# Slot-release, window-ready and index-ring signalling of the gather and aggregate loop, with a new pacing of the root-product rounds

A Trainium2 kernel in raw Bass, reviewed for correctness before it was run.

## The reference

~~~python
import numpy as np
import jax
import jax.numpy as jnp
def _softmax(x, axis=-1):
    return jax.nn.softmax(x, axis=axis)
def _gelu(x):
    return jax.nn.gelu(x, approximate=True)
def _silu(x):
    return jax.nn.silu(x)
def _sigmoid(x):
    return jax.nn.sigmoid(x)
def _layernorm(x, axis=-1, eps=1e-05):
    m = jnp.mean(x, axis=axis, keepdims=True)
    v = jnp.var(x, axis=axis, keepdims=True)
    return (x - m) / jnp.sqrt(v + eps)
def _scatter_add(tgt, idx, src, axis=0):
    return tgt.at[idx].add(src)
def _segment_sum(src, seg, n):
    return jax.ops.segment_sum(src, seg, n)
kernel_name = 'mk_gnn_resnorm_d2_gnn_r8_68098b'
def setup_inputs(seed: int=0):
    np.random.seed(seed)
    _w = jnp.asarray
    def _rec_inputs():
        import jax
        import jax.numpy as jnp
        _gk = jax.random.key(seed)
        x = -8.776e-05 + 1 * jax.random.normal(jax.random.fold_in(_gk, 1), (6250, 512), jnp.float32)
        src = jax.random.randint(jax.random.fold_in(_gk, 2), (100000,), 0, 6250, jnp.int32)
        dst = jnp.minimum((6250 * jax.random.uniform(jax.random.fold_in(_gk, 3), (100000,)) ** 2.0).astype(jnp.int32), 49999)
        _o = jnp.argsort(dst, stable=True)
        src = src[_o]
        dst = dst[_o]
        return (x, src, dst)
    x, src, dst = _rec_inputs()
    def _L0_gnn_setup():
        import jax, jax.numpy as jnp
        import numpy as np
        def _gcn_conv(x, edge_index, W, b):
            N = x.shape[0]
            loops = jnp.arange(N, dtype=edge_index.dtype)
            src = jnp.concatenate([edge_index[0], loops])
            dst = jnp.concatenate([edge_index[1], loops])
            deg = jax.ops.segment_sum(jnp.ones_like(dst, dtype=x.dtype), dst, num_segments=N)
            dinv = jnp.where(deg > 0, jax.lax.rsqrt(deg), 0.0)
            norm = dinv[src] * dinv[dst]
            xw = x @ W
            msgs = norm[:, None] * xw[src]
            out = jax.ops.segment_sum(msgs, dst, num_segments=N)
            return out + b
        key = jax.random.key(seed)
        ks = jax.random.split(key, 8)
        N, E = (1250, 20000)
        IN, OUT, TC = (512, 512, 256)
        x = jax.random.normal(ks[0], (N, IN), dtype=jnp.float32)
        t_emb = jax.random.normal(ks[1], (TC,), dtype=jnp.float32)
        edge_index = jax.random.randint(ks[2], (2, E), 0, N, dtype=jnp.int64)
        W = jax.random.normal(ks[3], (IN, OUT), dtype=jnp.float32) / np.sqrt(IN)
        b = jnp.zeros((OUT,), dtype=jnp.float32)
        Wt = jax.random.normal(ks[4], (TC, OUT), dtype=jnp.float32) / np.sqrt(TC)
        bt = jnp.zeros((OUT,), dtype=jnp.float32)
        return {'x': x, 't_emb': t_emb, 'edge_index': edge_index, 'W': W, 'b': b, 'Wt': Wt, 'bt': bt}
    _L0_gnn_all = _L0_gnn_setup()
    _L0_gnn_in = {k: v for k, v in _L0_gnn_all.items() if k in ('t_emb', 'W', 'b', 'Wt', 'bt')}
    del _L0_gnn_all
    def _L1_gnn_setup():
        import jax, jax.numpy as jnp
        import numpy as np
        N_NODES = 6250
        N_EDGES = 100000
        D_IN = 512
        D_OUT = 512
        def sage_conv(x, src, dst, Wl, Wr, b, num_nodes):
            msg = x[src]
            summed = jax.ops.segment_sum(msg, dst, num_segments=num_nodes)
            cnt = jax.ops.segment_sum(jnp.ones((src.shape[0],), dtype=x.dtype), dst, num_segments=num_nodes)
            mean = summed / jnp.maximum(cnt, 1.0)[:, None]
            return mean @ Wl.T + x @ Wr.T + b
        key = jax.random.key(seed)
        ks = jax.random.split(key, 8)
        s = 1.0 / np.sqrt(D_IN)
        x = jax.random.normal(ks[0], (N_NODES, D_IN), dtype=jnp.float32)
        edge_index = jax.random.randint(ks[1], (2, N_EDGES), 0, N_NODES, dtype=jnp.int64)
        Wl1 = jax.random.normal(ks[2], (D_OUT, D_IN), dtype=jnp.float32) * s
        Wr1 = jax.random.normal(ks[3], (D_OUT, D_IN), dtype=jnp.float32) * s
        b1 = jnp.zeros((D_OUT,), dtype=jnp.float32)
        Wl2 = jax.random.normal(ks[4], (D_IN, D_OUT), dtype=jnp.float32) * s
        Wr2 = jax.random.normal(ks[5], (D_IN, D_OUT), dtype=jnp.float32) * s
        b2 = jnp.zeros((D_IN,), dtype=jnp.float32)
        return {'x': x, 'edge_index': edge_index, 'Wl1': Wl1, 'Wr1': Wr1, 'b1': b1, 'Wl2': Wl2, 'Wr2': Wr2, 'b2': b2}
    _L1_gnn_all = _L1_gnn_setup()
    _L1_gnn_in = {k: v for k, v in _L1_gnn_all.items() if k in ('Wl1', 'Wr1', 'b1', 'Wl2', 'Wr2', 'b2')}
    del _L1_gnn_all
    return {'x': x, 'src': src, 'dst': dst, 'L0_gnn_t_emb': _L0_gnn_in['t_emb'], 'L0_gnn_W': _L0_gnn_in['W'], 'L0_gnn_b': _L0_gnn_in['b'], 'L0_gnn_Wt': _L0_gnn_in['Wt'], 'L0_gnn_bt': _L0_gnn_in['bt'], 'L1_gnn_Wl1': _L1_gnn_in['Wl1'], 'L1_gnn_Wr1': _L1_gnn_in['Wr1'], 'L1_gnn_b1': _L1_gnn_in['b1'], 'L1_gnn_Wl2': _L1_gnn_in['Wl2'], 'L1_gnn_Wr2': _L1_gnn_in['Wr2'], 'L1_gnn_b2': _L1_gnn_in['b2']}
def reference(x, src, dst, L0_gnn_t_emb, L0_gnn_W, L0_gnn_b, L0_gnn_Wt, L0_gnn_bt, L1_gnn_Wl1, L1_gnn_Wr1, L1_gnn_b1, L1_gnn_Wl2, L1_gnn_Wr2, L1_gnn_b2):
    import jax
    import jax.numpy as jnp
    def _L0_gnn_ref(x, t_emb, edge_index, W, b, Wt, bt):
        import jax, jax.numpy as jnp
        import numpy as np
        def _gcn_conv(x, edge_index, W, b):
            N = x.shape[0]
            loops = jnp.arange(N, dtype=edge_index.dtype)
            src = jnp.concatenate([edge_index[0], loops])
            dst = jnp.concatenate([edge_index[1], loops])
            deg = jax.ops.segment_sum(jnp.ones_like(dst, dtype=x.dtype), dst, num_segments=N)
            dinv = jnp.where(deg > 0, jax.lax.rsqrt(deg), 0.0)
            norm = dinv[src] * dinv[dst]
            xw = x @ W
            msgs = norm[:, None] * xw[src]
            out = jax.ops.segment_sum(msgs, dst, num_segments=N)
            return out + b
        h = _gcn_conv(x, edge_index, W, b)
        time_emb = t_emb @ Wt + bt
        return h + time_emb
    def _L1_gnn_ref(x, edge_index, Wl1, Wr1, b1, Wl2, Wr2, b2):
        import jax, jax.numpy as jnp
        import numpy as np
        N_NODES = 6250
        N_EDGES = 100000
        D_IN = 512
        D_OUT = 512
        def sage_conv(x, src, dst, Wl, Wr, b, num_nodes):
            msg = x[src]
            summed = jax.ops.segment_sum(msg, dst, num_segments=num_nodes)
            cnt = jax.ops.segment_sum(jnp.ones((src.shape[0],), dtype=x.dtype), dst, num_segments=num_nodes)
            mean = summed / jnp.maximum(cnt, 1.0)[:, None]
            return mean @ Wl.T + x @ Wr.T + b
        src, dst = (edge_index[0], edge_index[1])
        n = x.shape[0]
        h = sage_conv(x, src, dst, Wl1, Wr1, b1, n)
        h = jax.nn.relu(h)
        return sage_conv(h, src, dst, Wl2, Wr2, b2, n)
    edge_index = jnp.stack([src, dst])
    x = _layernorm(x + _L0_gnn_ref(x, L0_gnn_t_emb, edge_index, L0_gnn_W, L0_gnn_b, L0_gnn_Wt, L0_gnn_bt), axis=-1)
    x = _layernorm(x + _L1_gnn_ref(x, edge_index, L1_gnn_Wl1, L1_gnn_Wr1, L1_gnn_b1, L1_gnn_Wl2, L1_gnn_Wr2, L1_gnn_b2), axis=-1)
    return x
_drawn_inputs = setup_inputs
def setup_inputs(seed=0):
    import zlib
    import numpy as np
    out = dict(_drawn_inputs(seed))
    spreads = {'L0_gnn_b': (0.0, 0.1),
     'L0_gnn_bt': (0.0, 0.1),
     'L1_gnn_b1': (0.0, 0.1),
     'L1_gnn_b2': (0.0, 0.1)}
    factors = {}
    for name, (base, spread) in spreads.items():
        noise = np.random.default_rng([zlib.crc32(name.encode()), seed]).standard_normal(out[name].shape)
        drawn = base * np.exp(spread * noise) if base else spread * noise
        out[name] = jnp.asarray(drawn.astype(out[name].dtype))
    for name, factor in factors.items():
        out[name] = (out[name] * factor).astype(out[name].dtype)
    return out
~~~

## The kernel before

This version passed the check below.

Parts that the change does not touch are left out, as marked.

~~~python
import concourse.bass as bass
from concourse import mybir
from contextlib import ExitStack
def gnn_resnorm(nc, x, src, dst, t_emb, w0, b0, wt, bt, wl1t, wr1t, b1, wl2t, wr2t, b2, out):
    fp32, bf16 = mybir.dt.float32, mybir.dt.bfloat16
    i32, i16 = mybir.dt.int32, mybir.dt.int16
    ALU, ACT = mybir.AluOpType, mybir.ActivationFunctionType
    N, D = x.shape
    E = src.shape[0]
    P = 128
    T = -(-N // P)
    TAIL = N - (T - 1) * P
    KD = D // P
    KE = t_emb.shape[0] // P
    EPS = 1e-5
    H = P // 2
    WT = 2 * T
    WIN_BITS = 127
    assert WT + 1 <= WIN_BITS
    CH = 2
    GROUP = CH * P
    SLOTS = 10
    HR = 5
    REAL = -(-E // GROUP)
    NG = REAL + 1
    NBLK = REAL // SLOTS
    TAIL_GROUP = NBLK * SLOTS
    assert REAL == TAIL_GROUP + 1 and NBLK % 2 == 1
    NC = NG * CH
    QC = 7
    CQ = NC // QC
    NW = TAIL_GROUP // HR
    SB = -(-NG // P)
    PR = 2
    SORT_GAP = 6500
    HID = 2
    LAG = 3
    FIN_AT, DEV_AT, NORM_AT = 3, 4, 6
    NL = 3
    EC = -(-E // P)
    TWOS = [(t, min(2, T // 7 - t % (T // 7))) for t in range(T) if t % (T // 7) % 2 == 0]
    PAIRS = len(TWOS) // 7
    assert len(TWOS) == 7 * PAIRS
    HB = 34
    EPAD = NG * GROUP
    NB, BT = 7, T // 7
    assert EC % HB == 0 and NB * BT == T and EC // HB % 2 == 1
    assert CQ * QC == NC and CQ <= P and EPAD > P * EC
    ctx = ExitStack()
    with ctx:
        def sb(name, shape, dt, scope=ctx):
            return scope.enter_context(nc.sbuf_tensor(name, shape, dt))
        def pb(name, shape, dt):
            return ctx.enter_context(nc.psum_tensor(name, shape, dt))
        def sem(name):
            return ctx.enter_context(nc.semaphore(name))
        src_rows = nc.dram_tensor("src_rows", [NG, GROUP], i32, kind="Internal").ap()
        dst_rows = nc.dram_tensor("dst_rows", [NG, GROUP], i32, kind="Internal").ap()
        table0 = nc.dram_tensor("table0", [T * P, D], fp32, kind="Internal").ap()
        rows32 = [nc.dram_tensor(f"rows32_{n}", [(T + 3) * P, D], fp32, kind="Internal").ap() for n in range(1, NL)]
        tables = [table0] + rows32
        X = sb("X", [P, T, D], fp32)
# ... lines 63 to 106 left out
        stage = sb("stage", [P, 2, BT, D], fp32, mid)
        cnt = sb("cnt", [P, T], fp32, mid)
        n_w = sb("n_w", [P, T, 2], fp32, mid)
        end_w = sb("end_w", [P, WT], fp32, mid)
        grp_f = sb("grp_f", [P, 2, WT], fp32, mid)
        grp_i = sb("grp_i", [P, 2, WT], i32, mid)
        grp_s = sb("grp_s", [P, 2, WT], i32, mid)
        end_g = sb("end_g", [P, WT], fp32, mid)
        iota_w = sb("iota_w", [P, WT + 1], fp32, mid)
        iota_s = sb("iota_s", [P, SB], fp32, mid)
        pick = sb("pick", [P, SB + 2, WT], fp32, mid)
        ended_s = sb("ended_s", [P, SB], fp32, mid)
        ended_h = sb("ended_h", [P, 1], fp32, mid)
        ended_t = sb("ended_t", [P, 1], fp32, mid)
        rooted_w = sb("rooted_w", [P, 2], fp32, mid)
        half_last = sb("half_last", [P, 1], fp32, mid)
        src_nat = sb("src_nat", [P, QC, P], i32, mid)
        drow_nat = sb("drow_nat", [P, QC, P], i32, mid)
        src_f = sb("src_f", [P, QC, P], fp32, mid)
        drow_f = sb("drow_f", [P, QC, P], fp32, mid)
        late_wt = sb("late_wt", [P, KE, D], fp32, mid)
        tcol = sb("tcol", [P, KE, 2], fp32, mid)
        bin_row = sb("bin_row", [P, D], fp32, mid)
        mid.close()
        oh = sb("oh", [P, SLOTS, CH, H], fp32)
        oh_next = sb("oh_next", [P, CH, H], fp32)
        W = sb("W", [P, 2, KD, D], fp32)
        selfbuf = sb("selfbuf", [P, D], fp32)
# ... lines 135 to 170 left out
            out_stored ended_ps ended_copied base_ps rel_made b_loaded end_copied b2_added slot_claimed x_tail_zero""".split()
        names += """order_read order_ps order_known sort_loaded sort_consts sort_oh_made sort_ranked sort_placed
            sort_counted sort_scattered sort_taken sort_read sort_made sort_done""".split()
        S = {n: sem(n) for n in names}
        slot_full = [sem(f"slot_full{n}") for n in range(SLOTS)]
        slot_read = [sem(f"slot_read{n}") for n in range(SLOTS)]
        block = ctx.enter_context(nc.Block())
        X2 = X[:, :, :].rearrange("p t d -> p (t d)")
        def tile_of_x(t1):
            return X2[:, bass.ds(t1 * D - D, D)]
        def fills(n, L):
            return L * (NBLK + (n == 0))
        def own_loads(L):
            return (0, 0, T + 2, 2 * T + 5)[L]
        def column(per_node, t1):
            return per_node[:, bass.ds(t1 - 1, 1)]
        def product(L, t1):
            return prod_ps[:, bass.ds(((t1 + T * L) % PR) * D, D)]
        def hidden(t1):
            return hbuf[:, :, :].rearrange("p b d -> p (b d)")[:, bass.ds((t1 % HID) * D, D)]
        def ended_before(which, g, groups):
            return nc.values_load_multi_w_load_instructions(
                ended[0:1, bass.ds(g, groups + 1)], engines=[which], min_val=0, max_val=WT,
                skip_runtime_bounds_check_because="a count of the windows, made by a sum of as many comparisons")[1]
        def halves_before(which, b):
            return nc.values_load_multi_w_load_instructions(
                halves[0:1, bass.ds(b * (SLOTS // HR), SLOTS // HR + 1)], engines=[which], min_val=0, max_val=WT,
                skip_runtime_bounds_check_because="a count of the windows, made by a sum of as many comparisons")[1]
        def last_half(which):
# ... lines 200 to 206 left out
        def tile_at(w1, lag):
            return nc.s_assert_within(((w1 + 1) >> 1) - (lag + 1) // 2, 1, T, skip_runtime_bounds_check_because="the first windows are left out")
        def each(eng, first, end, part, most=WT):
            with eng.If(end > first):
                with eng.Fori(first & WIN_BITS, end) as w:
# ... lines 212 to 223 left out
        def _(sp):
# ... lines 225 to 275 left out
            for n, (first, many) in enumerate(TWOS):
                b, k = first // BT, first % BT
                sp.wait_ge(S["staged_act"], n + 1)
                sp.wait_ge(S["staged_dve"], first + many - n - 1)
                sp.dma_start(table0[first * P:(first + many) * P, :].rearrange("(t p) d -> p t d", p=P),
                             stage[:, b % 2, k:k + many, :]).then_inc(stored[b % 2], 16)
# ... lines 282 to 308 left out
        def _(pool):
# ... lines 310 to 324 left out
            nc.gpsimd.iota(iota_row[:, :], [[1, P]], base=0, channel_multiplier=0,
                           allow_small_or_imprecise_dtypes=True).then_inc(S["consts_made"], 1)
            pool.wait_ge(S["consts_made"], 1)
            nc.gpsimd.affine_select(out=ident[:, :], in_=ident[:, :], compare_op=ALU.not_equal, fill=1.0, base=0,
                                    pattern=[[-1, P]], channel_multiplier=1).then_inc(S["consts_made"], 1)
            pool.wait_ge(S["hist_done"], 1)
            nc.gpsimd.iota(iota_w[:, :], [[1, WT + 1]], base=0, channel_multiplier=0,
                           allow_small_or_imprecise_dtypes=True)
            nc.gpsimd.iota(iota_s[:, :], [[P, SB]], base=0, channel_multiplier=1,
                           allow_small_or_imprecise_dtypes=True).then_inc(S["consts_made"], 1)
            pool.wait_ge(S["order_known"], 1)
            with pool.If(pool.value_load(unsorted[0:1, 0:1], min_val=0, max_val=EPAD) > 0):
                nc.gpsimd.affine_select(out=before[:, :], in_=ones[:, :], compare_op=ALU.is_gt, fill=0.0, base=0,
# ... lines 338 to 341 left out
                with pool.Fori(0, EC) as c:
                    pool.wait_ge(S["sort_placed"], c + 1)
                    for k, rows in enumerate((src_rows, dst_rows)):
                        pool.sem_inc(S["sort_taken"], 1)
                        nc.gpsimd.indirect_dma_start(
                            out=rows.rearrange("g (e a) -> (g e) a", a=1),
                            out_offset=bass.IndirectOffsetOnAxis(ap=place_i[:, 0:1], axis=0),
                            in_=edge_val[:, k:k + 1], in_offset=None,
                            bounds_check=last_edge, oob_is_err=False).then_inc(S["sort_scattered"], 16)
                pool.wait_ge(S["sort_done"], 2)
            pool.nop()
            pool.wait_ge(S["zero_stored"], 16 * 6)
            for L in range(NL):
                if L == 0:
                    pool.wait_ge(S["stage_stored0"], 16 * 4 * PAIRS)
                    pool.wait_ge(S["stage_stored1"], 16 * 3 * PAIRS)
                elif L == 1:
                    pool.wait_ge(S["x_stored"], 16 * T)
                else:
                    pool.wait_ge(S["h_stored"], 16 * (T + HID + LAG))
                def gather(blk, half, groups):
                    pool.wait_ge(S["idx_copied"], blk + ((NBLK + 1) * L + 1))
                    for n in range(groups):
                        pool.wait_ge(slot_read[n], blk + (fills(n, L) + 1))
                        pool.sem_inc(S["slot_claimed"], 1)
                        for j in range(CH):
                            at = (half * SLOTS + n) * CH + j
                            nc.gpsimd.indirect_dma_start(
                                out=raw[:, n, j, :], out_offset=None, in_=tables[L][:, :],
                                in_offset=bass.IndirectOffsetOnAxis(ap=idx_ring[:, at:at + 1], axis=0),
                            ).then_inc(slot_full[n], 16)
                with pool.Fori(0, NBLK - 1, 2) as blk:
                    gather(blk, 0, SLOTS)
                    gather(blk + 1, 1, SLOTS)
                gather(NBLK - 1, 0, SLOTS)
                gather(NBLK, 1, 1)
        @block.vector
        def _(dve):
            v = nc.vector
            count = [0]
            def link(ins):
                count[0] += 1
                ins.then_inc(S["chain"], 1)
# ... lines 385 to 404 left out
            v.tensor_copy(unsorted[0:1, 0:1], aggT_ps[0:1, 0:1]).then_inc(S["order_known"], 1)
            def one_hots(b, half):
                dve.wait_ge(S["oh_used"], b + 1)
                lo_b = dst_lo[:, bass.ds(b * HB, HB)].unsqueeze(1).to_broadcast([P, P, HB])
# ... lines 409 to 419 left out
            link(v.tensor_scalar(rcnt[:, :], cnt[:, :], 1.0, None, ALU.max))
            v.tensor_scalar(dinv[:, :], cnt[:, :], 1.0, None, ALU.add).then_inc(S["deg_made"], 1)
            link(v.reciprocal(rcnt[:, :], rcnt[:, :]))
            dve.wait_ge(S["deg_made"], 2)
# ... lines 424 to 433 left out
            with dve.If(dve.value_load(unsorted[0:1, 0:1], min_val=0, max_val=EPAD) > 0):
# ... lines 435 to 441 left out
                v.tensor_scalar(sort_skip[:, :], sort_tile[:, :], 0.0, float(2 * EPAD), ALU.is_lt,
                                ALU.mult).then_inc(S["sort_done"], 1)
                dve.wait_ge(S["sort_done"], 1)
                with dve.Fori(0, EC) as c:
# ... lines 446 to 451 left out
                    v.tensor_tensor(sort_at[:, 0, :], aggT_ps[:, 0:WT], grp_f[:, 0, :],
                                    ALU.add).then_inc(S["sort_read"], 1)
                    dve.wait_ge(S["sort_read"], c * 3 + 1)
                    v.scalar_tensor_tensor(sort_at[:, 1, :], sort_at[:, 0, :], 1.0, sort_oh[:, :], ALU.mult, ALU.mult,
                                           accum_out=place[:, :]).then_inc(S["sort_read"], 1)
                    dve.wait_ge(S["sort_read"], c * 3 + 2)
                    v.tensor_tensor(place_i[:, :], place[:, :], sort_skip[:, col],
                                    ALU.add).then_inc(S["sort_read"], 1)
                    dve.wait_ge(S["sort_read"], c * 3 + 3)
                    dve.sem_inc(S["sort_placed"], 1)
                    dve.wait_ge(S["sort_counted"], c + 1)
                    dve.wait_ge(S["sort_scattered"], (c + 1) * 32)
                dve.sem_inc(S["sort_done"], 1)
            dve.nop()
            link(v.tensor_copy(grp_i[:, 1, :], grp_f[:, 1, :]))
            link(v.tensor_scalar(grp_s[:, 1, :], grp_i[:, 1, :], 8, None, ALU.arith_shift_right))
            v.tensor_scalar(half_last[:, :], iota_s[:, 0:1], float(HR), float(HR - 1), ALU.mult, ALU.add)
            link(v.tensor_scalar(rooted_w[:, 1:2], iota_s[:, 0:1], 1.0, float(T + 1), ALU.add, ALU.min))
            link(v.tensor_scalar(end_g[:, :], grp_s[:, 1, :], 0.0, float(REAL - 1), ALU.max, ALU.min))
            v.tensor_copy(end_at[0:1, :], end_g[0:1, :])
            for q in range(SB):
                v.tensor_scalar(pick[:, q, :], end_g[:, :], iota_s[:, q:q + 1], 0.0, ALU.is_le,
                                ALU.add, accum_out=ended_s[:, q:q + 1])
            v.tensor_scalar(pick[:, SB, :], end_g[:, :], half_last[:, :], 0.0, ALU.is_le, ALU.add,
                            accum_out=ended_h[:, :])
            link(v.tensor_scalar(pick[:, SB + 1, 0:T], end_g[:, :].rearrange("p (t h) -> p t h", h=2)[:, :, 1],
                                 half_last[:, :], 0.0, ALU.is_le, ALU.add, accum_out=ended_t[:, :]))
            link(v.tensor_scalar(rooted_w[:, 0:1], ended_t[:, :], 1.0, rooted_w[:, 1:2], ALU.add, ALU.max))
            v.tensor_scalar(rooted_w[:, 0:1], rooted_w[:, 0:1], float(T + 1), None,
                            ALU.min).then_inc(S["ended_made"], 1)
            dve.wait_ge(S["rows_loaded"], 32)
            v.tensor_copy(drow_f[0:CQ, :, :], drow_nat[0:CQ, :, :])
            v.tensor_scalar(src_f[0:CQ, :, :], src_nat[0:CQ, :, :], 0.0, float(N - 1), ALU.max,
                            ALU.min).then_inc(S["rows_cast"], 1)
            def biases():
                dve.wait_ge(S["bias_ps"], 1)
# ... lines 488 to 498 left out
            def relative_targets():
# ... lines 500 to 506 left out
                v.tensor_scalar(dst_rel[:, 0:NC], dst_f[:, :], -1.0, float(H), ALU.max,
                                ALU.min).then_inc(S["rel_made"], 1)
                dve.wait_ge(S["rel_made"], 1)
            dve.wait_ge(S["x_loaded"], 16 * (1 + (T - 1) // 8))
            for n, (first, many) in enumerate(TWOS):
# ... lines 512 to 514 left out
                if many == 2:
                    t = first + 1
                    v.tensor_scalar(stage[:, b % 2, t % BT, :], X[:, t, :], dinv[:, t:t + 1], None,
                                    ALU.mult).then_inc(S["staged_dve"], 1)
                if n == 8:
                    biases()
# ... lines 521 to 525 left out
            def own_rows(L, r):
                with dve.If(r > 1):
                    prev = nc.s_assert_within(r - 1, 1, T, skip_runtime_bounds_check_because="round 1 is left out")
                    dve.wait_ge(S["root_ready"], r + (T + 1) * (L - 1))
                    if L == 1:
                        v.tensor_tensor(tile_of_x(prev), root_ps[:, :], b_all[:, :],
                                        ALU.add).then_inc(S["root_added"], 1)
                    else:
                        v.tensor_tensor(tile_of_x(prev), b_all[:, :], tile_of_x(prev),
                                        ALU.add).then_inc(S["b2_added"], 1)
                        dve.wait_ge(S["b2_added"], prev)
                        v.tensor_tensor(tile_of_x(prev), root_ps[:, :], tile_of_x(prev),
                                        ALU.add).then_inc(S["root_added"], 1)
                dve.nop()
            def finish(L, t1):
# ... lines 541 to 546 left out
                if L == 1:
                    v.scalar_tensor_tensor(tile_of_x(t1), product(L, t1), scale, tile_of_x(t1), ALU.mult,
                                           ALU.add).then_inc(S["prod_read"], 1)
                    return
                v.scalar_tensor_tensor(tile_of_x(t1), product(L, t1), scale, tile_of_x(t1), ALU.mult, ALU.add,
                                       accum_out=column(sums, t1)).then_inc(S["prod_read"], 1)
                dve.wait_ge(S["prod_read"], t1 + (T * L + PR + LAG))
                v.tensor_scalar(column(sums, t1), column(sums, t1), -1.0 / D, None,
                                ALU.mult).then_inc(S["mean_ready"], 1)
            def add_halves(L, w1, h):
                if h == 0:
                    dve.wait_ge(S["aggT_done"], tile_at(w1, 0) + T * L)
                dve.wait_ge(S["half_taken"], w1 + WT * L)
                v.tensor_tensor(agg[h * H:(h + 1) * H, :], sum_ps[0:H, :], half_sum[:, :],
                                ALU.add).then_inc(S["agg_ready"], 1)
            def own_part(t1):
                dve.wait_ge(S["agg_ready"], t1 * 2)
                v.scalar_tensor_tensor(agg[:, :], tile_of_x(t1), column(dinv, t1), agg[:, :], ALU.mult,
                                       ALU.add).then_inc(S["own_added"], 1)
                dve.wait_ge(S["own_added"], t1)
                v.tensor_tensor(tile_of_x(t1), selfT_ps[:, :], tile_of_x(t1), ALU.add).then_inc(S["x_biased"], 1)
            def norm(L, t1):
                ends = L // 2 * T
# ... lines 570 to 572 left out
                v.tensor_scalar(tile_of_x(t1), tile_of_x(t1), column(sums, t1), column(root, t1), ALU.add,
                                ALU.mult).then_inc(S["norm_ready"], 1)
            for L in range(NL):
                def window_end(w1):
                    g = dve.value_load(end_at[0:1, bass.ds(w1 - 1, 1)], min_val=0, max_val=REAL - 1)
                    dve.wait_ge(S["next_used"], w1 + WT * L)
                    v.tensor_copy(dst_end[:, :], dst_tab[:, bass.ds(g * CH, CH)]).then_inc(S["end_copied"], 1)
                    dve.wait_ge(S["end_copied"], w1 + WT * L)
                    for j in range(CH):
# ... lines 582 to 597 left out
                    dve.nop()
                def half_block(which, cols, read, times):
                    dve.wait_ge(read, times)
                    v.tensor_tensor(
                        oh[:, which * HR:(which + 1) * HR, :, :].rearrange("p n j e -> p (n j) e"),
                        iota_ps[:, 0:H].unsqueeze(1).to_broadcast([P, HR * CH, H]),
                        dst_rel[:, cols].unsqueeze(2).to_broadcast([P, HR * CH, H]),
                        ALU.is_equal).then_inc(S["oh_made"], 1)
                def groups(b):
                    ends = halves_before(mybir.EngineType.DVE, b)
                    if L > 0:
                        rounds = rooted_before(mybir.EngineType.DVE, b)
                    for half in range(2):
                        if L > 0:
                            each(dve, rounds[half], rounds[half + 1], lambda r: own_rows(L, r), T + 1)
                        each(dve, ends[half], ends[half + 1], window_end)
                        half_block(1 - half, bass.ds(b * (SLOTS * CH) + (half + 1) * HR * CH, HR * CH),
                                   slot_read[(SLOTS - 1, HR - 1)[half]], b + (fills(1, L) + half + 1))
                half_block(0, slice(0, HR * CH), slot_read[0], fills(0, L) + 1)
                if L == 0:
                    dve.wait_ge(S["b0_all_ps"], 1)
                    dve.wait_ge(S["stage_stored0"], 16 * 4 * PAIRS)
                    dve.wait_ge(S["stage_stored1"], 16 * 3 * PAIRS)
                if L == 1:
                    dve.wait_ge(S["x_stored"], 16 * T)
                elif L == 2:
                    dve.wait_ge(S["x_reloaded"], 16 * T)
                if L > 0:
                    dve.wait_ge(S["b_loaded"], 16 * L)
                with dve.Fori(0, NBLK) as b:
                    groups(b)
                ends = last_half(mybir.EngineType.DVE)
# ... lines 630 to 640 left out
        def _(act):
# ... lines 642 to 660 left out
            for n, (first, many) in enumerate(TWOS):
# ... lines 662 to 664 left out
                a.activation(stage[:, b % 2, first % BT, :], X[:, first, :], ACT.Copy,
                             scale=dinv[:, first:first + 1]).then_inc(S["staged_act"], 1)
                if n == 15:
                    edge_tables()
# ... lines 669 to 685 left out
            def window_end(L, w1):
                act.wait_ge(S["sum_ready"], w1 + WT * L)
                a.activation(half_sum[:, :], sum_ps[H:P, :], ACT.Copy).then_inc(S["half_taken"], 1)
                with act.If((w1 & 1) < 1):
                    take_transposed(L, tile_at(w1, 0))
# ... lines 691 to 710 left out
            for L in range(NL):
                if L == 1:
                    act.wait_ge(S["x_stored"], 16 * T)
                elif L == 2:
                    act.wait_ge(S["h_stored"], 16 * (T + HID + LAG))
                if L > 0:
                    act.dma_start(selfbuf[:, :], rows32[L - 1][P:2 * P, :]).then_inc(S["self_loaded"], 16)
                def groups(b):
                    ends = halves_before(mybir.EngineType.Activation, b)
                    if L > 0:
                        rounds = rooted_before(mybir.EngineType.Activation, b)
                    for half in range(2):
                        if L > 0:
                            each(act, rounds[half], rounds[half + 1], lambda r: own_rows(L, r), T + 1)
                        each(act, ends[half], ends[half + 1], lambda w1: window_end(L, w1))
                    act.wait_ge(slot_read[SLOTS - 1], b + (fills(1, L) + 2))
                    next_indices(b % 2, (b + 2) % (NBLK + 1))
                with act.Fori(0, NBLK) as b:
                    groups(b)
                ends = last_half(mybir.EngineType.Activation)
                each(act, ends[0], ends[1], lambda w1: window_end(L, w1))
                act.wait_ge(slot_read[0], fills(0, L + 1) + 1)
                next_indices(NBLK % 2, 1)
                if L == 1:
                    act.wait_ge(S["root_ready"], T + 2)
                    act.dma_start(W[:, 1, :, :], wr2t.rearrange("(k p) d -> p k d", p=P)).then_inc(S["wr_loaded"], 16)
                    act.wait_ge(S["root_added"], T + 1 + LAG)
                    act.dma_start(b_all[:, :], b2.rearrange("(a d) -> a d", a=1).to_broadcast([P, D])
                                  ).then_inc(S["b_loaded"], 16)
                    act.wait_ge(S["h_stored"], 16 * (1 + HID + LAG))
                    act.wait_ge(S["self_loaded"], 16 * own_loads(2))
                    act.dma_start(selfbuf[:, :], rows32[1][0:P, :]).then_inc(S["self_loaded"], 16)
                    rectify(L, T - 1)
                    rectify(L, T)
# ... lines 745 to 748 left out
                    if L == 0:
                        take_own(1)
            act.wait_ge(S["self_loaded"], 16 * own_loads(3))
        @block.tensor
        def _(pe):
            mm = nc.tensor.matmul
            def clear(bank, cols):
                return mm(bank[:, 0:cols], zeros[:, :], zeros[:, 0:1].to_broadcast([P, cols]), start=True, stop=False,
                          skip_group_check=True)
            pe.sem_inc(S["oh_used"], 2)
            pe.sem_inc(S["aggT_done"], 1)
            pe.sem_inc(S["root_ready"], 1)
            for n in range(SLOTS):
                pe.sem_inc(slot_read[n], 1)
            pe.sem_inc(S["next_used"], 1)
            pe.sem_inc(S["prod_ready"], LAG)
            pe.wait_ge(S["consts_made"], 2)
            pe.wait_ge(S["order_read"], 1)
            mm(aggT_ps[0:1, 0:1], fall_sum[:, :], ones[:, 0:1], start=True, stop=True).then_inc(S["order_ps"], 1)
            clear(hist_ps, T)
            def count(b, half):
                pe.wait_ge(S["oh_ready"], b + 1)
                for c in range(HB):
                    last = mm(hist_ps[:, 0:T], oh_lo[:, half, :, c], oh_hi[:, half, :, c], start=False, stop=False,
                              skip_group_check=True)
                last.then_inc(S["oh_used"], 1)
            with pe.Fori(0, EC // HB - 1, 2) as b:
                count(b, 0)
                count(b + 1, 1)
            count(EC // HB - 1, 0)
            mm(hist_ps[:, 0:T], zeros[:, :], zeros[:, 0:T], start=False, stop=True,
               skip_group_check=True).then_inc(S["hist_done"], 1)
            pe.wait_ge(S["deg_made"], 1)
            for h in range(2):
# ... lines 783 to 785 left out
            with pe.If(pe.value_load(unsorted[0:1, 0:1], min_val=0, max_val=EPAD) > 0):
                clear(aggT_ps, WT)
                with pe.Fori(0, EC) as c:
                    pe.wait_ge(S["sort_oh_made"], c + 1)
                    mm(aggT_ps[:, 0:WT], before[:, :], sort_oh[:, :], start=False, stop=True,
                       skip_group_check=True).then_inc(S["sort_ranked"], 1)
                    pe.wait_ge(S["sort_read"], c * 3 + 1)
                    mm(aggT_ps[:, 0:WT], not_before[:, :], sort_oh[:, :], start=False, stop=True,
                       skip_group_check=True).then_inc(S["sort_counted"], 1)
            pe.nop()
            pe.wait_ge(S["loads_done"], 16 * (3 + 2 * KE))
            for k in range(KE):
                mm(selfT_ps[0:2, :], tcol[:, k, :], late_wt[:, k, :], start=(k == 0), stop=False)
            mm(selfT_ps[0:2, :], ones[0:2, 0:2], bin_row[0:2, :], start=False, stop=True).then_inc(S["bias_ps"], 1)
            pe.wait_ge(S["b0_made"], 1)
            mm(selfT_ps[:, :], ones[0:1, :], bin_row[0:1, :], start=True, stop=True).then_inc(S["b0_all_ps"], 1)
            pe.wait_ge(S["ended_made"], 1)
            for q in range(SB):
                nc.tensor.transpose(hist_ps[0:1, q * P:(q + 1) * P], ended_s[:, q:q + 1], ident[:, :])
            nc.tensor.transpose(aggT_ps[0:1, P:2 * P], ended_h[:, :], ident[:, :])
            nc.tensor.transpose(aggT_ps[0:1, 0:P], rooted_w[:, 0:1], ident[:, :]).then_inc(S["ended_ps"], 1)
            pe.wait_ge(S["ended_copied"], 1)
            mm(hist_ps[:, 0:SB * P], ones[0:1, :], ended_f[0:1, :], start=True, stop=True).then_inc(S["base_ps"], 1)
            pe.wait_ge(S["rows_cast"], 1)
            for rows, banks, done in ((src_f, tmp_ps[0:2], "src_ps"), (drow_f, tmp_ps[2:4], "dst_ps")):
                for q in range(QC):
                    last = nc.tensor.transpose(banks[q // 4][:, q % 4 * CQ:(q % 4 + 1) * CQ], rows[0:CQ, q, :],
                                               ident[0:CQ, 0:CQ])
                last.then_inc(S[done], 1)
            pe.wait_ge(S["tabs_made"], 2)
            def window_end(L, n, w1):
                win = w1 + WT * L
                mm(sum_ps[:, 0:1], zeros[:, :], zeros[:, 0:1], start=False, stop=True,
                   skip_group_check=True).then_inc(S["sum_ready"], 1)
                with pe.If((w1 & 1) > 0):
                    with pe.If(w1 > 2):
                        weigh(L, tile_at(w1, 2), 0)
                    pe.nop()
                    add_next(n, win)
                with pe.Else():
                    with pe.If(w1 > 2):
                        weigh(L, tile_at(w1, 2), 1)
                    pe.nop()
                    add_next(n, win)
                    transpose_sum(L, tile_at(w1, 0))
                pe.nop()
            def add_next(n, win):
                pe.wait_ge(S["next_made"], win)
                pe.wait_ge(S["agg_ready"], win)
                add_rows(oh_next, n, True).then_inc(S["next_used"], 1)
            def transpose_sum(L, t1):
                if L == 0:
                    pe.wait_ge(S["own_added"], t1)
                for k in range(KD):
                    last = nc.tensor.transpose(aggT_ps[:, k * P:(k + 1) * P], agg[:, k * P:(k + 1) * P], ident[:, :])
                last.then_inc(S["aggT_done"], 1)
            def weigh(L, t1, half):
                if half == 0:
                    pe.wait_ge(S["wl_loaded"], 16 * (L + 1))
                    pe.wait_ge(S["prod_read"], t1 + (T * L + LAG))
                    pe.wait_ge(S["aggT_ready"], t1 + (T * L + LAG))
                for k in range(half * KD // 2, (half + 1) * KD // 2):
                    last = mm(product(L, t1), aggT[:, k * P:(k + 1) * P], W[:, 0, k, :], start=(k == 0),
                              stop=(k == KD - 1))
                if half == 1:
                    last.then_inc(S["prod_ready"], 1)
            def add_rows(of, n, fresh):
                for j in range(CH):
                    last = mm(sum_ps[j * H:(j + 1) * H, :], of[:, j, :], raw[:, n, j, :], start=fresh, stop=False,
                              skip_group_check=True)
                return last
            def by_weights(out_ps, xT, n, done):
                for k in range(KD):
                    last = mm(out_ps, xT[:, k * P:(k + 1) * P], W[:, n, k, :], start=(k == 0),
                              stop=(k == KD - 1))
                last.then_inc(done, 1)
            def own_rows(L, r):
                pe.wait_ge(S["root_added"], r + (T * (L - 1) + LAG))
                pe.wait_ge(S["selfT_ready"], r + (T + 2) * (L - 1))
                by_weights(root_ps[:, :], selfT, 1, S["root_ready"])
                pe.wait_ge(S["self_loaded"], (r + (own_loads(L) + L - 1)) * 16)
                transpose_own(selfbuf)
            def transpose_own(rows):
                for k in range(KD):
                    last = nc.tensor.transpose(selfT_ps[:, k * P:(k + 1) * P], rows[:, k * P:(k + 1) * P],
                                               ident[:, :])
                last.then_inc(S["selfT_done"], 1)
            clear(sum_ps, D)
            for L in range(NL):
# ... lines 875 to 885 left out
                def groups(b):
                    ends = ended_before(mybir.EngineType.PE, b * SLOTS, SLOTS)
                    if L > 0:
                        rounds = rooted_before(mybir.EngineType.PE, b)
                    for n in range(SLOTS):
                        if L > 0 and n % HR == 0:
                            each(pe, rounds[n // HR], rounds[n // HR + 1], lambda r: own_rows(L, r), T + 1)
                        group(b, n, ends[n], ends[n + 1])
                def group(b, n, first, end):
                    if n % HR == 0:
                        pe.wait_ge(S["oh_made"], b * (SLOTS // HR) + ((NW + 1) * L + n // HR + 1))
                    pe.wait_ge(slot_full[n], b * (16 * CH) + 16 * CH * (fills(n, L) + 1))
                    with pe.If(end > first):
                        add_rows(oh[:, n, :, :], n, False)
                        with pe.Fori(first & WIN_BITS, end) as w:
                            window_end(L, n, nc.s_assert_within(
                                w + 1, 1, WT, skip_runtime_bounds_check_because="a window of the graph"))
                        mm(sum_ps[:, 0:1], zeros[:, :], zeros[:, 0:1], start=False, stop=False,
                           skip_group_check=True).then_inc(slot_read[n], 1)
                    with pe.Else():
                        add_rows(oh[:, n, :, :], n, False).then_inc(slot_read[n], 1)
                    pe.nop()
                with pe.Fori(0, NBLK) as b:
                    groups(b)
                ends = ended_before(mybir.EngineType.PE, TAIL_GROUP, 1)
                group(NBLK, 0, ends[0], ends[1])
                weigh(L, T, 0)
                weigh(L, T, 1)
_INS = ['x', 'src', 'dst', 'L0_gnn_t_emb', 'L0_gnn_W', 'L0_gnn_b', 'L0_gnn_Wt', 'L0_gnn_bt', 'L1_gnn_Wl1', 'L1_gnn_Wr1',
        'L1_gnn_b1', 'L1_gnn_Wl2', 'L1_gnn_Wr2', 'L1_gnn_b2']
_TRANSPOSED = ('L1_gnn_Wl1', 'L1_gnn_Wr1', 'L1_gnn_Wl2', 'L1_gnn_Wr2')
def build(nc, arrays):
    args = [nc.dram_tensor(f"in_{n}", arrays[f"in_{n}"].shape, mybir.dt.from_np(arrays[f"in_{n}"].dtype),
                           kind="ExternalInput").ap() for n in _INS]
    out = nc.dram_tensor("out_0", arrays["in_x"].shape, mybir.dt.float32, kind="ExternalOutput").ap()
    gnn_resnorm(nc, *args, out)
def kernel(**inputs):
    import numpy as np
    import concourse.bacc as bacc
# ... lines 925 to 933 left out
~~~

## The change

The change removes most of the dummy matmuls that the tensor engine issued only to signal. A gather slot is now released by the first matmul of the following group, and the first window end of a group is announced by that group's own second matmul. The activation engine refills an index-ring half as soon as the block's last gather has landed. The root-product rounds, formerly one per half block, now follow a quadratic schedule over 60 half blocks, so more of them run early, when few windows end.

~~~diff
--- before.py
+++ after.py
@@ -36,8 +36,10 @@
     HID = 2
     LAG = 3
     FIN_AT, DEV_AT, NORM_AT = 3, 4, 6
     NL = 3
+    ROUND_HALVES = 60
+    assert ROUND_HALVES < NW
     EC = -(-E // P)
     TWOS = [(t, min(2, T // 7 - t % (T // 7))) for t in range(T) if t % (T // 7) % 2 == 0]
     PAIRS = len(TWOS) // 7
     assert len(TWOS) == 7 * PAIRS
@@ -118,8 +120,10 @@
         ended_s = sb("ended_s", [P, SB], fp32, mid)
         ended_h = sb("ended_h", [P, 1], fp32, mid)
         ended_t = sb("ended_t", [P, 1], fp32, mid)
         rooted_w = sb("rooted_w", [P, 2], fp32, mid)
+        rooted_f = sb("rooted_f", [P, 1], fp32, mid)
+        rooted_i = sb("rooted_i", [P, 1], i32, mid)
         half_last = sb("half_last", [P, 1], fp32, mid)
         src_nat = sb("src_nat", [P, QC, P], i32, mid)
         drow_nat = sb("drow_nat", [P, QC, P], i32, mid)
         src_f = sb("src_f", [P, QC, P], fp32, mid)
@@ -179,8 +183,10 @@
         def tile_of_x(t1):
             return X2[:, bass.ds(t1 * D - D, D)]
         def fills(n, L):
             return L * (NBLK + (n == 0))
+        def free_again(n, L, uses):
+            return L * (NBLK + (n in (0, SLOTS - 1))) + 1 + uses
         def own_loads(L):
             return (0, 0, T + 2, 2 * T + 5)[L]
         def column(per_node, t1):
             return per_node[:, bass.ds(t1 - 1, 1)]
@@ -361,9 +367,9 @@
                     pool.wait_ge(S["h_stored"], 16 * (T + HID + LAG))
                 def gather(blk, half, groups):
                     pool.wait_ge(S["idx_copied"], blk + ((NBLK + 1) * L + 1))
                     for n in range(groups):
-                        pool.wait_ge(slot_read[n], blk + (fills(n, L) + 1))
+                        pool.wait_ge(slot_read[n], blk + free_again(n, L, 0))
                         pool.sem_inc(S["slot_claimed"], 1)
                         for j in range(CH):
                             at = (half * SLOTS + n) * CH + j
                             nc.gpsimd.indirect_dma_start(
@@ -465,9 +471,14 @@
             dve.nop()
             link(v.tensor_copy(grp_i[:, 1, :], grp_f[:, 1, :]))
             link(v.tensor_scalar(grp_s[:, 1, :], grp_i[:, 1, :], 8, None, ALU.arith_shift_right))
             v.tensor_scalar(half_last[:, :], iota_s[:, 0:1], float(HR), float(HR - 1), ALU.mult, ALU.add)
-            link(v.tensor_scalar(rooted_w[:, 1:2], iota_s[:, 0:1], 1.0, float(T + 1), ALU.add, ALU.min))
+            link(v.tensor_scalar(rooted_f[:, :], iota_s[:, 0:1], -1.0 / ROUND_HALVES, 1.0 - 1.0 / ROUND_HALVES, ALU.mult,
+                                 ALU.add))
+            link(v.tensor_scalar(rooted_f[:, :], rooted_f[:, :], 0.0, None, ALU.max))
+            link(v.tensor_tensor(rooted_f[:, :], rooted_f[:, :], rooted_f[:, :], ALU.mult))
+            link(v.tensor_scalar(rooted_i[:, :], rooted_f[:, :], -float(T), float(T + 1), ALU.mult, ALU.add))
+            link(v.tensor_copy(rooted_w[:, 1:2], rooted_i[:, :]))
             link(v.tensor_scalar(end_g[:, :], grp_s[:, 1, :], 0.0, float(REAL - 1), ALU.max, ALU.min))
             v.tensor_copy(end_at[0:1, :], end_g[0:1, :])
             for q in range(SB):
                 v.tensor_scalar(pick[:, q, :], end_g[:, :], iota_s[:, q:q + 1], 0.0, ALU.is_le,
@@ -611,10 +622,10 @@
                         if L > 0:
                             each(dve, rounds[half], rounds[half + 1], lambda r: own_rows(L, r), T + 1)
                         each(dve, ends[half], ends[half + 1], window_end)
                         half_block(1 - half, bass.ds(b * (SLOTS * CH) + (half + 1) * HR * CH, HR * CH),
-                                   slot_read[(SLOTS - 1, HR - 1)[half]], b + (fills(1, L) + half + 1))
-                half_block(0, slice(0, HR * CH), slot_read[0], fills(0, L) + 1)
+                                   slot_read[(SLOTS - 1, HR - 1)[half]], b + free_again((SLOTS - 1, HR - 1)[half], L, half))
+                half_block(0, slice(0, HR * CH), slot_read[0], free_again(0, L, 0))
                 if L == 0:
                     dve.wait_ge(S["b0_all_ps"], 1)
                     dve.wait_ge(S["stage_stored0"], 16 * 4 * PAIRS)
                     dve.wait_ge(S["stage_stored1"], 16 * 3 * PAIRS)
@@ -722,15 +733,15 @@
                     for half in range(2):
                         if L > 0:
                             each(act, rounds[half], rounds[half + 1], lambda r: own_rows(L, r), T + 1)
                         each(act, ends[half], ends[half + 1], lambda w1: window_end(L, w1))
-                    act.wait_ge(slot_read[SLOTS - 1], b + (fills(1, L) + 2))
+                    act.wait_ge(slot_full[SLOTS - 1], b * (16 * CH) + 16 * CH * (fills(SLOTS - 1, L) + 1))
                     next_indices(b % 2, (b + 2) % (NBLK + 1))
                 with act.Fori(0, NBLK) as b:
                     groups(b)
                 ends = last_half(mybir.EngineType.Activation)
                 each(act, ends[0], ends[1], lambda w1: window_end(L, w1))
-                act.wait_ge(slot_read[0], fills(0, L + 1) + 1)
+                act.wait_ge(slot_read[0], free_again(0, L + 1, 0))
                 next_indices(NBLK % 2, 1)
                 if L == 1:
                     act.wait_ge(S["root_ready"], T + 2)
                     act.dma_start(W[:, 1, :, :], wr2t.rearrange("(k p) d -> p k d", p=P)).then_inc(S["wr_loaded"], 16)
@@ -757,9 +768,9 @@
                           skip_group_check=True)
             pe.sem_inc(S["oh_used"], 2)
             pe.sem_inc(S["aggT_done"], 1)
             pe.sem_inc(S["root_ready"], 1)
-            for n in range(SLOTS):
+            for n in range(SLOTS - 1):
                 pe.sem_inc(slot_read[n], 1)
             pe.sem_inc(S["next_used"], 1)
             pe.sem_inc(S["prod_ready"], LAG)
             pe.wait_ge(S["consts_made"], 2)
@@ -814,10 +825,8 @@
                 last.then_inc(S[done], 1)
             pe.wait_ge(S["tabs_made"], 2)
             def window_end(L, n, w1):
                 win = w1 + WT * L
-                mm(sum_ps[:, 0:1], zeros[:, :], zeros[:, 0:1], start=False, stop=True,
-                   skip_group_check=True).then_inc(S["sum_ready"], 1)
                 with pe.If((w1 & 1) > 0):
                     with pe.If(w1 > 2):
                         weigh(L, tile_at(w1, 2), 0)
                     pe.nop()
@@ -831,9 +840,10 @@
                 pe.nop()
             def add_next(n, win):
                 pe.wait_ge(S["next_made"], win)
                 pe.wait_ge(S["agg_ready"], win)
-                add_rows(oh_next, n, True).then_inc(S["next_used"], 1)
+                add_chunk(oh_next, n, 0, True)
+                add_chunk(oh_next, n, 1, True).then_inc(S["next_used"], 1)
             def transpose_sum(L, t1):
                 if L == 0:
                     pe.wait_ge(S["own_added"], t1)
                 for k in range(KD):
@@ -848,13 +858,13 @@
                     last = mm(product(L, t1), aggT[:, k * P:(k + 1) * P], W[:, 0, k, :], start=(k == 0),
                               stop=(k == KD - 1))
                 if half == 1:
                     last.then_inc(S["prod_ready"], 1)
-            def add_rows(of, n, fresh):
-                for j in range(CH):
-                    last = mm(sum_ps[j * H:(j + 1) * H, :], of[:, j, :], raw[:, n, j, :], start=fresh, stop=False,
-                              skip_group_check=True)
-                return last
+            def add_chunk(of, n, j, fresh):
+                return mm(sum_ps[j * H:(j + 1) * H, :], of[:, j, :], raw[:, n, j, :], start=fresh, stop=False,
+                          skip_group_check=True)
+            def after_sums():
+                return mm(sum_ps[:, 0:1], zeros[:, :], zeros[:, 0:1], start=False, stop=False, skip_group_check=True)
             def by_weights(out_ps, xT, n, done):
                 for k in range(KD):
                     last = mm(out_ps, xT[:, k * P:(k + 1) * P], W[:, n, k, :], start=(k == 0),
                               stop=(k == KD - 1))
@@ -895,21 +905,25 @@
                     if n % HR == 0:
                         pe.wait_ge(S["oh_made"], b * (SLOTS // HR) + ((NW + 1) * L + n // HR + 1))
                     pe.wait_ge(slot_full[n], b * (16 * CH) + 16 * CH * (fills(n, L) + 1))
                     with pe.If(end > first):
-                        add_rows(oh[:, n, :, :], n, False)
+                        add_chunk(oh[:, n, :, :], n, 0, False).then_inc(slot_read[(n - 1) % SLOTS], 1)
+                        add_chunk(oh[:, n, :, :], n, 1, False).then_inc(S["sum_ready"], 1)
                         with pe.Fori(first & WIN_BITS, end) as w:
+                            with pe.If(w > first):
+                                after_sums().then_inc(S["sum_ready"], 1)
+                            pe.nop()
                             window_end(L, n, nc.s_assert_within(
                                 w + 1, 1, WT, skip_runtime_bounds_check_because="a window of the graph"))
-                        mm(sum_ps[:, 0:1], zeros[:, :], zeros[:, 0:1], start=False, stop=False,
-                           skip_group_check=True).then_inc(slot_read[n], 1)
                     with pe.Else():
-                        add_rows(oh[:, n, :, :], n, False).then_inc(slot_read[n], 1)
+                        add_chunk(oh[:, n, :, :], n, 0, False).then_inc(slot_read[(n - 1) % SLOTS], 1)
+                        add_chunk(oh[:, n, :, :], n, 1, False)
                     pe.nop()
                 with pe.Fori(0, NBLK) as b:
                     groups(b)
                 ends = ended_before(mybir.EngineType.PE, TAIL_GROUP, 1)
                 group(NBLK, 0, ends[0], ends[1])
+                after_sums().then_inc(slot_read[0], 1)
                 weigh(L, T, 0)
                 weigh(L, T, 1)
 _INS = ['x', 'src', 'dst', 'L0_gnn_t_emb', 'L0_gnn_W', 'L0_gnn_b', 'L0_gnn_Wt', 'L0_gnn_bt', 'L1_gnn_Wl1', 'L1_gnn_Wr1',
         'L1_gnn_b1', 'L1_gnn_Wl2', 'L1_gnn_Wr2', 'L1_gnn_b2']
~~~

## The check

The check is the build for the chip, then a run in the instruction-level simulator with its race detector on. The run must end, and the outputs must be finite and agree with the reference within bounds. The ways it can end:

A. it passes
B. a data race: two accesses to the same memory (SBUF, PSUM or DRAM) that nothing orders, a PSUM bank conflict among them
C. a semaphore race: a wait that different increments can meet, or an increment or clear that is not ordered with a wait and can change what the wait sees
D. deadlock or hang: instructions wait on each other for ever, whether the build finds the cycle, the simulator stops, or the run times out
E. NaN or inf turns up in an output or on the way
F. wrong values: finite, but they differ from the reference by more than the check allows
G. a read of memory that was never written or still holds another tile's data, or an access out of bounds
H. the build refuses the kernel: no space, an operand or instruction that the hardware rules do not allow, or a check of the builder such as low-precision accumulation
I. the chip stops the program with an error

## The review, before the run

Sizes: T=49, WT=98, NBLK=39, SLOTS=10, HR=5, NW=78, and the tail group uses slot 0.

**slot_read counts.** Group n increments `slot_read[(n - 1) % SLOTS]`.
- Slots 1 to 8 start at 1 and gain 39 per layer.
- Slot 0 starts at 1 and gains 39 from the n=1 groups plus one from `after_sums().then_inc(slot_read[0], 1)`, so 40.
- Slot 9 starts at 0 (`range(SLOTS - 1)`) and gains 40 from the n=0 groups, tail included.

`free_again` gives 39L+1+uses for the middle slots and 40L+1+uses for slots 0 and 9. For slot 9 in block b, the value 40L+b+1 is reached by group (b,0), which follows every read by (b-1,9). For slot 0 in the next layer, 40(L+1)+1 is reached exactly by the trailing matmul.

**Cycles.** Slot 9's gather now needs PE at (b,0) of the same block. Group (b,0)'s own waits are for slot 0's gather, earlier in Pool order, and the half 0 one-hots, made earlier. `half_block(1)` waits for (b,0), and `half_block(0)` waits for (b,5) through slot_read[4] ≥ 39L+b+2. Group (b,5) needs `oh_made` from `half_block(1)`, which precedes it on DVE. No cycle among these.

**In-order completion.** Releasing slot n-1 on chunk 0 of group n relies on matmuls completing in program order. The Trainium skill's "TensorE: Matmul & The Clock Gate" states this. The old code relied on it too: chunk 1 released both chunks.

**sum_ready.** There is one increment per window: chunk 1 for the first, `after_sums` under `w > first` for the rest. ACT reads `sum_ps[H:P]` after it, and DVE reads `sum_ps[0:H]` after `half_taken`. PE's next write to the bank waits `agg_ready` ≥ win in `add_next`, so no bank conflict. `after_sums` adds zero onto columns whose bits are already set.

**Stop flag.** No matmul of the window sums on `sum_ps` has stop=True any more. The skill's "PSUM — Partial Sum Buffer" says the last flag changes nothing on hardware, and every such matmul has `skip_group_check=True`. A small simulator risk remains.

**Rounds.** The new value is T+1 − T·f², with f = max(0, 1−(p+1)/60). It gives 2.62 at p=0, 4.21 at p=1 and 50 from p=59. It is integer after `rooted_i`, monotone, and capped at T+1. The maximum with `ended_t`+1 is kept, so a tile's root still precedes its finish.

There are still 50 rounds per layer, which fits `own_loads` (51, then 52). Several rounds now run in one half. PE round r waits `root_added`, DVE round r waits `root_ready` of round r-1, and `selfT_ready` and `self_loaded` count per round, so back-to-back rounds stay in step. In layer 2, PE round 2 also needs DVE past `x_reloaded`; nothing shown makes that depend on PE's group 0. The new DVE steps are linked through `chain`.

**Index ring (least trust).** ACT now waits `slot_full[SLOTS - 1]` ≥ 32b + 32(39L+1), then `next_indices` overwrites half b%2. The count is right: slot 9 gets 39 fills of 32 per layer, and a later fill cannot start until PE has seen this one. The wait names only slot 9's two gathers, though.

Slots 1 to 8 of the block read the same half and signal other semaphores. Slot 0 is covered through PE's (b,0). In early blocks, where no window end or round brings PE's progress, no wait of ACT names slots 1 to 8. The order rests on Pool taking its indices in issue order while generating descriptors. The skill's "DMA: Bandwidth & Descriptors" puts that generation on the Q7 cores, and says a later descriptor's completion on the same queue implies earlier reads are done. A detector that treats each gather's index read as unordered until its own completion would report a race here.

**Space.** Two [P,1] tensors in `mid` shift later `mid` tensors slightly. The raw gathers wait for all stage stores, so a changed overlay with them looks harmless; the omitted allocations cannot be checked.

**Idx count.** `idx_copied` still gains 40 per layer, and the final ACT wait on slot 0 is unchanged in value.

Chances: A 61, B 22, C 4, D 5, E 1, F 2, G 2, H 2, I 1.

Forecast: A

## The result

The version passed the check. It also gave the right result on a Trainium2 chip.

## Why

The run passed with the race detector on, and the chip gave the right result. What follows is read from the code. None of the slips named was run.

**Slot release.** Group n of PE now frees slot n-1 with its first matmul: `add_chunk(oh[:, n, :, :], n, 0, False).then_inc(slot_read[(n - 1) % SLOTS], 1)`. This comes after every read of slot n-1, including the reads that `add_next` makes of the same slot during window ends. Freeing slot n on its own chunk 1 would have let Pool refill `raw` while `add_next` still read it.

The counts match. Slot 9 starts at 0 and gets 40 increments a layer, because the tail group is also an n=0 group. Slot 0 starts at 1 and gets 39, plus one from the trailing `after_sums().then_inc(slot_read[0], 1)`.

`free_again` adds `NBLK + 1` for both. For slot 9 in block b it asks for 40L+b+1, which group (b,0) supplies after (b-1,9) has read the slot. With the old `fills`, layer 1 would have asked for 40+b. For b above 0, group (b-1,0) supplies that, before (b-1,9) reads. Pool's earlier wait for slot 8 would still hold it behind chunk 0 of (b-1,9), but not behind chunk 1 or `add_next`: a race. Keeping `range(SLOTS)` for the initial increments would have shifted slot 9 in the same way.

**No circular wait.** In DVE's program, `half_block(1, …)` of block b comes after the half 0 rounds and windows, and it waits for PE's (b,0). In PE's program (b,0) comes before (b,5), and (b,5) is the first group that needs that one-hot half. Pool issues slot 0's gather before slot 9's wait, so slot 9's wait does not hold up (b,0).

**Window sums.** Each window still raises `sum_ready` once: chunk 1 for the first window of a group, `after_sums` under `w > first` for the others. Chunk 1 follows chunk 0 in PE order, so both halves of `sum_ps` are complete. PE's next write to the bank is in `add_next`, behind `pe.wait_ge(S["agg_ready"], win)`, after ACT and DVE have read. Dropping the `w > first` test would have raised the count twice for a group's first window. `after_sums` adds zero times zero to columns already written, so it changes no value.

**Rounds.** The schedule runs from 2.62 at p=0 to exactly 50 from p=59. Rows from p=60 on are clamped to zero before squaring by `0.0, None, ALU.max`. Without the clamp the square would grow again and the table would fall. The conversion to integer may round either way, since the sequence stays monotone and ends at `T + 1`. The later max with `ended_t` plus one keeps each root ahead of its tile's finish. Several rounds in one half still alternate: DVE round r waits for `root_ready` of PE round r-1, and PE waits for `root_added`.

**Index ring.** ACT now overwrites a ring half after `act.wait_ge(slot_full[SLOTS - 1], …)`. The count can only be met by block b's two slot 9 gathers, since the next fill of slot 9 needs PE to have seen them. The old wait on `slot_read[SLOTS - 1]` followed PE's waits on all ten slots. The new wait names slot 9, and reaches slot 0 through PE's (b,0).

For slots 1 to 8, where no window end or round brings PE's progress to ACT, the visible order is that Pool issued their gathers earlier in its program. The detector reported nothing. Whether it counts the index read as done at issue, or by order on the queue, is not settled by the evidence, nor is anything inside the omitted `next_indices`.

## On a chip

A simulator pass leaves open whether, on silicon, the index reads of slots 1 to 8 are always finished when slot 9's gathers signal, since that is a matter of when the Q7 cores read `idx_ring`. The result on the chip was right, but that does not exclude a rare late read. That the Q7 cores build these descriptors rests on the DMA skill page used in the review; the exact moment of the index read rests on nothing shown.

## The review in hindsight

The forecast was right. The deciding step was the count per slot, "Slot 9 starts at 0 (`range(SLOTS - 1)`) and gains 40 from the n=0 groups, tail included", set against `free_again`, followed by placing the new slot 9 wait in the order of Pool, PE and DVE.

The place given the least trust, the index ring, was well chosen: there the new wait is weaker than the old one. The 22 put on a race reflected a real gap in what the code shows.

One argument there is loose. The review leans on the rule that "a later descriptor's completion on the same queue implies earlier reads are done". That rule concerns the data that descriptors read, within one queue of one DMA engine. Reading `idx_ring` to build descriptors would come before that, on the Q7 cores; the review also names that Pool takes its indices in issue order.

## What to carry to other kernels

When a release moves from a consumer to the step after it, recount every semaphore over a whole layer, with initial increments and tail trips, because slots at the wrap can gain one more than the rest. Then place each new wait in every engine's program order to see that the releasing step does not need anything the waiter does after that wait. When a wait on the last consumer becomes a wait on the last producer, list which other accesses the old wait covered and what still orders each of them.
